# A change to a kernel

A Trainium2 kernel in Tile for eight cores. Each change is traced through the code before it is run; then its result is given, and at the end why.

## The inputs

From the reference program:

~~~python
kernel_name = 'mk_seq_postln_d1_jaxref_r4_ce2c85'
~~~

The reference program's inputs, by name, type and shape, before any split over the cores:

~~~text
L0_attn_x: bfloat16 [1, 4096, 256]
L0_attn_W_in: bfloat16 [1024, 256]
L0_attn_W_conv: bfloat16 [512, 1, 4]
L0_attn_b_conv: bfloat16 [512]
L0_attn_W_dt: bfloat16 [512, 512]
L0_attn_b_dt: bfloat16 [512]
L0_attn_W_B: bfloat16 [16, 512]
L0_attn_W_C: bfloat16 [16, 512]
L0_attn_A_log: bfloat16 [512, 16]
L0_attn_W_out: bfloat16 [256, 512]
L0_ffn_router_weight: bfloat16 [32, 256]
L0_ffn_e_score_bias: bfloat16 [32]
L0_ffn_gate_up_proj: bfloat16 [32, 256, 256]
L0_ffn_down_proj: bfloat16 [32, 256, 128]
L0_ffn_shared_gate_w: bfloat16 [256, 256]
L0_ffn_shared_up_w: bfloat16 [256, 256]
L0_ffn_shared_down_w: bfloat16 [256, 256]
~~~

## The kernel

This version passes the check below.

~~~python
from contextlib import nullcontext
import ml_dtypes
import numpy as np
from concourse import mybir
import concourse.bass as bass
F = mybir.dt.float32
B = mybir.dt.bfloat16
ALU = mybir.AluOpType
AF = mybir.ActivationFunctionType
GROUPS = [list(range(8))]
NJ = 4
ALL = ("core_a", "core_b", "hbm")
def input_shard_spec():
    return {"L0_ffn_gate_up_proj": (ALL, None, None), "L0_ffn_down_proj": (ALL, None, None)}
def _consts():
    k = np.arange(128)
    ident = np.eye(128, dtype=np.float32)
    ysel = np.zeros((128, 4, 32), np.float32)
    for g in range(4):
        ysel[:, g, :] = (8 * g + k[:, None] // 16) == np.arange(32)[None, :]
    sel = np.zeros((128, 8, 128), np.float32)
    for g in range(8):
        sel[:, g, :] = (k[:, None] % 64) == (8 * g + k[None, :] // 16)
    mask = np.ones((8, NJ), np.float32)
    mask[0, 0] = 0.0
    return ident, ysel.reshape(128, -1), sel.reshape(128, -1).astype(ml_dtypes.bfloat16), mask
def _weave(main, sides):
    live = [[g, at, rate, 0.0] for g, at, rate in sides]
    for i, _ in enumerate(main):
        for s in live:
            if i >= s[1] and s[0] is not None:
                s[3] += s[2]
                while s[3] >= 1.0 and s[0] is not None:
                    s[3] -= 1.0
                    if next(s[0], "end") == "end":
                        s[0] = None
    rest = [s[0] for s in live if s[0] is not None]
    while rest:
        rest = [g for g in rest if next(g, "end") != "end"]
class _InOrder:
    def __init__(self, tc, eng):
        self.tc, self.eng, self.on = tc, eng, False
    def __getattr__(self, name):
        fn = getattr(self.eng, name)
        def call(*a, **k):
            r = fn(*a, **k)
            if self.on:
                self.tc.keep_in_program_order(r)
            return r
        return call
def kernel(tc, ins, outs):
    nc = tc.nc
    V, G, S, P = (_InOrder(tc, e) for e in (nc.vector, nc.gpsimd, nc.scalar, nc.tensor))
    Y = nc.sync
    I = {k.replace("L0_", ""): v for k, v in ins.items()}
    x = I["attn_x"]
    out = outs[0]
    ident_c, ysel_c, sel_c, mask_c = _consts()
    ident_d = nc.inline_tensor(ident_c, name="c_ident")
    ysel_d = nc.inline_tensor(ysel_c, name="c_ysel")
    sel_d = nc.inline_tensor(sel_c, name="c_sel")
    mask_d = nc.inline_tensor(mask_c, name="c_mask")
    with (
        tc.sbuf_pool(name="w", bufs=1) as wp,
        tc.sbuf_pool(name="st", bufs=2) as st,
        tc.sbuf_pool(name="fr", bufs=1) as fr,
        tc.sbuf_pool(name="sc", bufs=3) as sc,
        tc.sbuf_pool(name="bk", bufs=1) as bk,
        tc.psum_pool(name="py", bufs=1) as py,
        tc.psum_pool(name="pd", bufs=2) as pd,
        tc.psum_pool(name="pm", bufs=4) as pm,
        tc.psum_pool(name="pa", bufs=1) as pa,
    ):
        wz = wp.tile([128, 128], B, name="wz")
        V.memset(wz[:], 0.0)
        wu = py.tile([128, 128], F, name="wu", tag="yp")
        for _ in range(40):
            P.matmul(wu[:], wz[:], wz[:], start=True, stop=True)
        identf = wp.tile([128, 128], F, name="identf")
        S.dma_start(out=identf[:], in_=ident_d[:])
        win_n = st.tile([128, 4, 256], B, name="win_n", tag="gn", bufs=2)
        wi = I["attn_W_in"][:, :].rearrange("(c p) h -> p c h", p=128)
        S.dma_start(out=win_n[:], in_=wi[:, 0:4])
        warm = wp.tile([128, 1], F, name="warm")
        S.activation(warm[:], wz[:, 0:1], AF.Tanh)
        pid = Y.partition_id()
        xn = wp.tile([128, NJ, 256], B, name="xn")
        x4 = x[0].rearrange("(j r p) h -> r p j h", j=NJ, r=8)
        xsrc = x4[bass.ds(pid, 1)].rearrange("a p j h -> (a p) j h")
        Y.dma_start(out=xn[:, 0:1], in_=xsrc[:, 0:1])
        xh = wp.tile([NJ, 3, 256], B, name="xh")
        xf = x[0]
        xm = xf.rearrange("(m i) h -> m i h", i=128)[:, 125:128, :]
        Y.dma_start(out=xh[1:NJ], in_=xm[bass.ds(pid + 7, 3, 8)])
        Y.dma_start(out=xh[0:1], in_=xf[bass.ds(((pid + 7) % 8) * 128 + 125, 3), :].unsqueeze(0))
        mk = wp.tile([NJ, 1], F, name="mk")
        Y.dma_start(out=mk[:], in_=mask_d[bass.ds(pid, 1), :].rearrange("a p -> p a"))
        Y.dma_start(out=xn[:, 1:NJ], in_=xsrc[:, 1:NJ])
        wconv = wp.tile([128, 4, 4], B, name="wconv")
        S.dma_start(out=wconv[:], in_=I["attn_W_conv"][:, 0, :].rearrange("(b p) k -> p b k", p=128))
        wdt_n = st.tile([128, 4, 512], B, name="wdt_n", tag="gn4", bufs=1)
        S.dma_start(out=wdt_n[:], in_=I["attn_W_dt"][:, :].rearrange("(c p) h -> p c h", p=128))
        brow = wp.tile([1, 2, 512], B, name="brow")
        Y.dma_start(out=brow[:, 0, :], in_=I["attn_b_conv"][:].unsqueeze(0))
        Y.dma_start(out=brow[:, 1, :], in_=I["attn_b_dt"][:].unsqueeze(0))
        wbc_n = st.tile([32, 512], B, name="wbc_n", bufs=1)
        Y.dma_start(out=wbc_n[0:16, :], in_=I["attn_W_B"][:, :])
        Y.dma_start(out=wbc_n[16:32, :], in_=I["attn_W_C"][:, :])
        alog = wp.tile([8, 128], B, name="alog")
        al = I["attn_A_log"][:, :].flatten().rearrange("(b s a q) -> s b a q", b=4, s=8, a=2)
        for a_ in range(2):
            Y.dma_start(out=alog[4 * a_:4 * a_ + 4, :], in_=al[bass.ds(pid, 1), :, a_, :].rearrange("s b q -> (s b) q"))
        sel = wp.tile([128, 8, 128], B, name="sel")
        Y.dma_start(out=sel[:], in_=sel_d[:, :].rearrange("p (g m) -> p g m", g=8))
        winz_n = st.tile([128, 4, 256], B, name="winz_n", tag="gn", bufs=2)
        Y.dma_start(out=winz_n[:], in_=wi[:, 4:8])
        ident = wp.tile([128, 128], B, name="ident")
        V.tensor_copy(ident[:], identf[:])
        ev = [0]
        def evac(dst, src):
            ev[0] += 1
            if ev[0] % 2:
                V.tensor_copy(dst, src)
            else:
                S.copy(dst, src)
        def tbank():
            return pm.tile([128, 8, 128], B, name="tb", tag="mm")
        winT = wp.tile([128, 2, 2, 512], B, name="winT")
        def prep_win(half, src):
            t = tbank()
            for k in range(2):
                for c in range(4):
                    P.transpose(t[:, 4 * k + c, :], src[:, c, 128 * k:128 * k + 128], ident[:])
            t = t[:].rearrange("p (k c) m -> p k c m", k=2)
            o = winT[:, half].rearrange("p k (c m) -> p k c m", c=4)
            S.copy(o[:, :, 0:2], t[:, :, 0:2])
            (S.copy if half else V.tensor_copy)(o[:, :, 2:4], t[:, :, 2:4])
        xT = wp.tile([128, 2, NJ, 131], B, name="xT")
        def prep_x(j0, j1):
            t = tbank()
            for j in range(j0, j1):
                for k in range(2):
                    P.transpose(t[:, 4 * k + j, :], xn[:, j, 128 * k:128 * k + 128], ident[:])
            V.tensor_copy(xT[:, :, j0:j1, 3:131], t[:].rearrange("p (k j) m -> p k j m", k=2)[:, :, j0:j1])
        prep_x(0, 1)
        prep_win(0, win_n)
        def widen(parts):
            t = pm.tile([128, 4, 128], F, name="tw", tag="mm")
            for slot, part in enumerate(parts):
                n = part.shape[0]
                P.matmul(t[:, slot, :], part, ident[0:n, :], start=True, stop=True)
            return t
        V.tensor_scalar(xh[:], xh[:], mk[:], None, ALU.mult)
        for k in range(2):
            t = widen([xh[:, i, 128 * k:128 * k + 128] for i in range(3)])
            evac(xT[:, k, :, 0:3], t[:, 0:3, 0:NJ].rearrange("p i j -> p j i"))
        wcf = wp.tile([128, 4, 4], F, name="wcf")
        V.tensor_copy(wcf[:], wconv[:])
        dg = wp.tile([128, 4, 4, 128], B, name="dg")
        for b in range(4):
            for k in range(4):
                (V if k < 2 else G).tensor_scalar(dg[:, b, k, :], ident[:], wcf[:, b, k:k + 1], None, ALU.mult)
        wdtT = wp.tile([128, 4, 512], B, name="wdtT")
        wbcT = wp.tile([128, 4, 2, 8, 16], B, name="wbcT")
        def prep_front():
            for cc in range(2):
                t = tbank()
                for c2 in range(2):
                    for o in range(4):
                        ci = 2 * cc + c2
                        P.transpose(t[:, 4 * c2 + o, :], wdt_n[:, o, 128 * ci:128 * ci + 128], ident[:])
                evac(wdtT[:, 2 * cc:2 * cc + 2, :].rearrange("p c (o m) -> p (c o) m", o=4), t[:])
            t = widen([wbc_n[:, 128 * c:128 * c + 128] for c in range(4)])
            for i in range(2):
                (V.tensor_copy if i else S.copy)(wbcT[:, :, i], t[:, 0:4, 16 * i:16 * i + 16].unsqueeze(2).to_broadcast([128, 4, 8, 16]))
        V.tensor_scalar(brow[:, 1, :], brow[:, 1, :], 2.0, None, ALU.mult)
        ones1 = wp.tile([1, 128], B, name="ones1")
        V.memset(ones1[:], 1.0)
        mhalf = wp.tile([128, 1], F, name="mhalf")
        V.memset(mhalf[:], -0.5)
        aneg = wp.tile([128, 8], F, name="aneg")
        def prep_late():
            t = widen([alog[:]])
            S.activation(aneg[:], t[:, 0, 0:8], AF.Exp)
            V.tensor_scalar(aneg[:], aneg[:], -1.0, None, ALU.mult)
        last = {"hC": None, "exp": None, "silu": None}
        def after(ins):
            return tc.issue_after(ins) if ins is not None else nullcontext()
        recvs, bcs = [], []
        def front(j):
            xi2 = fr.tile([128, 2, 4, 131], B, name="xi2", tag="xi2")
            xi_hi, xi_lo = xi2[:, 0], xi2[:, 1]
            for b2 in range(2):
                ps = pm.tile([128, 2, 256], F, name="xi_ps", tag="mm")
                for b in range(2):
                    bb = 2 * b2 + b
                    for k in range(2):
                        P.matmul(ps[:, b, 0:131], winT[:, 0, k, 128 * bb:128 * bb + 128], xT[:, k, j, :],
                                 start=(k == 0), stop=(k == 1))
                S.copy(xi_hi[:, 2 * b2:2 * b2 + 2, :], ps[:, :, 0:131])
                V.tensor_tensor(xi_lo[:, 2 * b2:2 * b2 + 2, :], ps[:, :, 0:131], xi_hi[:, 2 * b2:2 * b2 + 2, :], ALU.subtract)
            yield
            if j == 0:
                prep_x(1, NJ)
                prep_front()
            ca = pm.tile([128, 4, 128], F, name="ca", tag="mm")
            for b in range(4):
                P.matmul(ca[:, b, :], brow[:, 0, 128 * b:128 * b + 128], ones1[:], start=True, stop=False)
                for q, xi in enumerate((xi_hi, xi_lo)):
                    for k in range(4):
                        P.matmul(ca[:, b, :], dg[:, b, k, :], xi[:, b, k:k + 128], start=False, stop=(q == 1 and k == 3))
            if j == 0:
                for _ in range(30):
                    P.matmul(wu[:], wz[:], wz[:], start=True, stop=True)
            th = fr.tile([128, 4, 128], F, name="th", tag="xi2")
            with after(last["exp"] if j == 1 else None):
                S.activation(th[:], ca[:], AF.Tanh, scale=0.5)
            yield
            u2 = fr.tile([128, 4, 128], F, name="u2")
            V.scalar_tensor_tensor(u2[:], th[:], 1.0, ca[:], ALU.add, ALU.mult)
            uh = fr.tile([128, 4, 128], B, name="uh")
            ul = fr.tile([128, 4, 128], B, name="ul")
            V.tensor_copy(uh[:], u2[:])
            (G if j else V).tensor_tensor(ul[:], u2[:], uh[:], ALU.subtract)
            yield
            dtp = pm.tile([128, 4, 128], F, name="dtp", tag="mm")
            for b in range(4):
                P.matmul(dtp[:, b, :], brow[:, 1, 128 * b:128 * b + 128], ones1[:], start=True, stop=False)
                for q, uu in enumerate((uh, ul)):
                    for c in range(4):
                        P.matmul(dtp[:, b, :], wdtT[:, c, 128 * b:128 * b + 128], uu[:, c, :], start=False, stop=(q == 1 and c == 3))
            pay = fr.tile([128, 2, 4, 128], F, name="pay")
            pays = fr.tile([128, 2, 4, 128], B, name="pays")
            S.activation(pay[:, 0], dtp[:], AF.Softplus, scale=0.5)
            S.copy(pays[:, 0], pay[:, 0])
            bcp = pm.tile([128, 2, 128], F, name="bcp", tag="mm")
            for i in range(2):
                for q, uu in enumerate((uh, ul)):
                    for c in range(4):
                        P.matmul(bcp[:, i, :], wbcT[:, c, i].rearrange("p d n -> p (d n)"), uu[:, c, :], start=(q == 0 and c == 0), stop=(q == 1 and c == 3))
            bcm = fr.tile([128, 2, 128], F, name="bcm")
            S.copy(bcm[:], bcp[:])
            yield
            V.scalar_tensor_tensor(pay[:, 1], u2[:], 0.125, pay[:, 0], ALU.mult, ALU.mult)
            (G if j else V).tensor_tensor(pays[:, 1], pay[:, 0], pays[:, 0], ALU.subtract)
            yield
            made[j] = (pay, pays, bcm)
            if j == 0:
                prep_late()
            yield
        made = {}
        recvw = fr.tile([128, 8, 128], F, name="recvw")
        def send(j):
            pay, pays, bcm = made.pop(j)
            rdt = fr.tile([128, 8, 128], B, name="rdt", bufs=2)
            rw = recvw[64 * (j % 2):64 * (j % 2) + 64]
            bce = fr.tile([128, 8, 256], F, name="bce", bufs=2)
            with tc.collective(replica_groups=GROUPS, shared_outs=[rdt[:], rw, bce[:]], sems=3, stream="f") as cc:
                s0, s1, s2 = cc.sems
                rr = "R (S p) b f -> S (b p) R f"
                n2 = cc.remote_dma_broadcast_einops(rw, pay[:, 1], remote_sem=s2, rearrange=rr)
                n0 = 0
                for q in range(2):
                    n0 += cc.remote_dma_broadcast_einops(rdt[64 * q:64 * q + 64], pays[:, q], remote_sem=s0, rearrange=rr)
                n1 = cc.remote_dma_broadcast_einops(bce[:], bcm[:].rearrange("p i f -> p (i f)"), remote_sem=s1, repeat="R p f -> S p R f")
                cc.wait_inc(s2, n2, acquire=[rw])
                cc.wait_inc(s0, n0, acquire=[rdt[:]])
                cc.wait_inc(s1, n1, acquire=[bce[:]])
            recv = (rdt, rw)
            recvs.append(recv)
            bcs.append(bce)
            yield
        hl = [wp.tile([128, 8], F, name=f"hl{i}") for i in range(2)]
        yrs = []
        UNITS = [(j, (0, 1)) for j in range(NJ)]
        PIECES = [(u, g, hf) for u, (j, hfs) in enumerate(UNITS) for g in (0, 4, 1, 5, 2, 6, 3, 7) for hf in hfs]
        def load(i):
            u, g, hf = PIECES[i]
            rdt, rw = recvs[UNITS[u][0]]
            rr = slice(4 * hf, 4 * hf + 4)
            dB = sc.tile([128, 512], F, name="dB", bufs=7)
            src = rw[8 * g:8 * g + 8, rr, :].rearrange("p r f -> p (r f)")
            Y.dma_start(out=dB[:], in_=src.unsqueeze(1).to_broadcast([8, 16, 512]))
            ps = pd.tile([128, 512], F, name="sp")
            P.matmul(ps[:], sel[:, g, :], rdt[:, rr, :].rearrange("p r f -> p (r f)"), start=True, stop=True)
            dA = sc.tile([128, 512], F, name="dA", bufs=7)
            ac = 4 * (g % 2) + g // 2
            last["exp"] = S.activation(dA[:], ps[:], AF.Exp, scale=aneg[:, ac:ac + 1]).ins
            return dA, dB
        def on_pool(i):
            return i >= 16 and i % 4 == 3
        def mul(i, dB):
            u, g, hf = PIECES[i]
            d1 = dB[:].rearrange("p (r f) -> p r f", r=4)
            bc = bcs[UNITS[u][0]][:].rearrange("p r (k f) -> p r k f", k=2)
            (G if on_pool(i) else V).tensor_tensor(d1, d1, bc[:, 4 * hf:4 * hf + 4, 0, :], ALU.mult)
        ysel = wp.tile([128, 4, 32], F, name="ysel")
        Y.dma_start(out=ysel[:], in_=ysel_d[:, :].rearrange("p (a m) -> p a m", m=32))
        def scan():
            n = len(PIECES)
            ahead = [load(i) for i in range(5)]
            for i in range(4):
                if i < 2 or on_pool(i):
                    mul(i, ahead[i][1])
            hcs, due, batches = [], [], []
            for i, (u, g, hf) in enumerate(PIECES):
                j, hfs = UNITS[u]
                nt = 64 * len(hfs)
                rr = slice(4 * hf, 4 * hf + 4)
                if i + 5 < n:
                    ahead.append(load(i + 5))
                if i + 4 < n and on_pool(i + 4):
                    mul(i + 4, ahead[i + 4][1])
                if i + 2 < n and not on_pool(i + 2):
                    mul(i + 2, ahead[i + 2][1])
                dA, dB = ahead[i]
                if g == 0 and hf == hfs[0]:
                    yp = py.tile([128, 512], F, name="yp", tag="yp")
                    ysb = sc.tile([64, 8, nt], F, name="ysb", tag="ysb", bufs=1)
                if hf == hfs[0]:
                    init = hl[(u + 1) % 2][:, g:g + 1] if u else 0.0
                h = sc.tile([128, 512], F, name="h", bufs=3)
                V.tensor_tensor_scan(h[:], dA[:], dB[:], init, ALU.mult, ALU.add)
                init = h[:, 511:512]
                bc = bcs[j][:].rearrange("p r (k f) -> p r k f", k=2)
                hC = sc.tile([128, 512], F, name="hC", bufs=6)
                last["hC"] = G.tensor_tensor(hC[:].rearrange("p (r f) -> p r f", r=4), h[:].rearrange("p (r f) -> p r f", r=4), bc[:, rr, 1, :], ALU.mult).ins
                if hf == hfs[-1] and u < len(UNITS) - 1:
                    G.tensor_copy(hl[u % 2][:, g:g + 1], h[:, 511:512])
                hcs.append((g, hf, hC))
                if i % 4 == 3:
                    batches.append((i + (1 if i < n - 1 else 0), yp, hcs))
                    hcs = []
                if batches and i == batches[0][0]:
                    reduce(*batches.pop(0)[1:])
                if due and i == due[0][0]:
                    due.pop(0)[1]()
                if g == 7 and hf == hfs[-1]:
                    ends = unit_end(u, yp, ysb)
                    due += [(i + 1, ends[0]), (i + 2, ends[1])]
                yield
            for _, fn in due:
                fn()
        def reduce(yp, hcs):
            for g_, hf_, hC_ in hcs:
                r0 = 64 * hf_ + 32 * (g_ // 4)
                P.matmul(yp[r0:r0 + 32, :], ysel[:, g_ % 4, :], hC_[:], start=(g_ % 4 == 0), stop=(g_ % 4 == 3))
        def unit_end(u, yp, ysb):
            def copy():
                S.copy(ysb[:, 0:4, :], yp[0:64, :].rearrange("p (r f) -> p r f", r=4))
                S.copy(ysb[:, 4:8, :], yp[64:128, :].rearrange("p (r f) -> p r f", r=4))
            def send():
                yr = bk.tile([128, 4, 128], F, name="yr", tag="yr", bufs=1)
                with tc.collective(replica_groups=GROUPS, shared_outs=[yr[:]], sems=1, stream="y") as cc:
                    (s0,) = cc.sems
                    n0 = cc.remote_dma_broadcast_einops(yr[:], ysb[:], remote_sem=s0, rearrange="R (b p) S f -> S (R p) b f", sizes={"p": 16})
                    cc.wait_inc(s0, n0, acquire=[yr[:]])
                yrs.append(yr)
            return copy, send
        wall = [wp.tile([128, 8, 768], B, name=f"wall{e}") for e in range(4)]
        wsh = wp.tile([128, 2, 768], B, name="wsh")
        woutT = wp.tile([128, 4, 256], B, name="woutT")
        rT = wp.tile([128, 2, 128], B, name="rT")
        ebias = wp.tile([128, 32], F, name="ebias")
        def prep_moe():
            gn = st.tile([128, 4, 2, 256], B, name="gn", tag="gn4", bufs=1)
            Y.dma_start(out=gn[:], in_=I["ffn_gate_up_proj"][:, :, :].rearrange("e (c p) h -> p e c h", p=128))
            dn = st.tile([128, 4, 2, 128], B, name="dn", tag="gn", bufs=2)
            Y.dma_start(out=dn[:], in_=I["ffn_down_proj"][:, :, :].rearrange("e (c p) i -> p e c i", p=128))
            prep_win(1, winz_n)
            wout_n = st.tile([128, 2, 512], B, name="wout_n", tag="gn", bufs=2)
            Y.dma_start(out=wout_n[:], in_=I["attn_W_out"][:, :].rearrange("(c p) h -> p c h", p=128))
            rt_n = st.tile([32, 256], B, name="rt_n", bufs=1)
            Y.dma_start(out=rt_n[:], in_=I["ffn_router_weight"][:, :])
            ebias_b = st.tile([128, 32], B, name="ebias_b", bufs=1)
            Y.dma_start(out=ebias_b[:], in_=I["ffn_e_score_bias"][:].partition_broadcast(128))
            sd_n = st.tile([128, 2, 256], B, name="sd_n", tag="wbc_n", bufs=1)
            Y.dma_start(out=sd_n[:], in_=I["ffn_shared_down_w"][:, :].rearrange("(c p) h -> p c h", p=128))
            own = st.tile([128, 4, 768], B, name="own", bufs=1)
            yield
            def own_copy(e):
                t = tbank()
                for c in range(2):
                    for k in range(2):
                        P.transpose(t[:, 2 * c + k, :], gn[:, e, c, 128 * k:128 * k + 128], ident[:])
                    P.transpose(t[:, 4 + c, :], dn[:, e, c, :], ident[:])
                S.copy(own[:, e, :], t[:, 0:6, :].rearrange("p q m -> p (q m)"))
            def own_send(e):
                with after(last["hC"]), tc.collective(replica_groups=GROUPS, shared_outs=[wall[e][:]], sems=1, stream=f"w{e}") as cc:
                    (s0,) = cc.sems
                    n0 = cc.remote_dma_broadcast_einops(wall[e][:], own[:, e, :], remote_sem=s0, repeat="R p f -> S p R f")
                    cc.wait_inc(s0, n0, acquire=[wall[e][:]])
            own_copy(0)
            own_send(0)
            yield
            own_copy(1)
            yield
            own_copy(2)
            yield
            own_copy(3)
            own_send(1)
            yield
            sg_n = st.tile([128, 2, 2, 256], B, name="sg_n", tag="gn4", bufs=1)
            Y.dma_start(out=sg_n[:, 0], in_=I["ffn_shared_gate_w"][:, :].rearrange("(c p) h -> p c h", p=128))
            Y.dma_start(out=sg_n[:, 1], in_=I["ffn_shared_up_w"][:, :].rearrange("(c p) h -> p c h", p=128))
            t = tbank()
            for b in range(4):
                for c in range(2):
                    P.transpose(t[:, 2 * b + c, :], wout_n[:, c, 128 * b:128 * b + 128], ident[:])
            S.copy(woutT[:].rearrange("p b (c m) -> p (b c) m", c=2), t[:])
            t = widen([rt_n[:, 128 * k:128 * k + 128] for k in range(2)])
            S.copy(rT[:], t[:, 0:2, :])
            V.tensor_copy(ebias[:], ebias_b[:])
            for _ in range(5):
                yield
            own_send(2)
            yield
            t = tbank()
            for i in range(2):
                for c in range(2):
                    for k in range(2):
                        P.transpose(t[:, 4 * i + 2 * c + k, :], sg_n[:, c, i, 128 * k:128 * k + 128], ident[:])
            S.copy(wsh[:, :, 0:512], t[:].rearrange("p (e q) m -> p e (q m)", e=2))
            t = tbank()
            for i in range(2):
                for c in range(2):
                    P.transpose(t[:, 2 * i + c, :], sd_n[:, c, 128 * i:128 * i + 128], ident[:])
            S.copy(wsh[:, :, 512:768], t[:, 0:4, :].rearrange("p (e q) m -> p e (q m)", e=2))
            yield
            yield
            own_send(3)
            yield
        def ln_stats(r, nt):
            stt = bk.tile([nt, 6], F, name="bst", tag="bst")
            V.bn_stats(stt[:], r[:])
            mv = bk.tile([nt, 2], F, name="bmv", tag="bmv")
            V.bn_aggr(mv[:], stt[:])
            ve = bk.tile([nt, 1], F, name="ve", tag="ve")
            V.tensor_scalar(ve[:], mv[:, 1:2], 1e-5, None, ALU.add)
            rs = bk.tile([nt, 1], F, name="rs", tag="rs")
            G.tensor_tensor(rs[:], ve[:], mhalf[0:nt], ALU.pow)
            return mv, rs
        def ln_apply(r, st_, o):
            mv, rs = st_
            V.tensor_scalar(o[:], r[:], mv[:, 0:1], rs[:], ALU.subtract, ALU.mult)
        def back_z(u):
            j, hfs = UNITS[u]
            nt = 64 * len(hfs)
            xTu = xT[:, :, j, 3:131]
            zp = pm.tile([128, 4, nt], F, name="zp", tag="mm")
            for b in range(4):
                for k in range(2):
                    P.matmul(zp[:, b, :], winT[:, 1, k, 128 * b:128 * b + 128], xTu[:, k], start=(k == 0), stop=(k == 1))
            tz = bk.tile([128, 4, nt], F, name="tz", tag="tz", bufs=1)
            S.activation(tz[:], zp[:], AF.Tanh, scale=0.5)
            yield
            sz = st.tile([128, 4, nt], F, name="sz", tag="gn", bufs=2)
            V.scalar_tensor_tensor(sz[:], tz[:], 1.0, zp[:], ALU.add, ALU.mult)
            szs[u] = sz
            yield
        szs = {}
        def back(u):
            j, hfs = UNITS[u]
            nt = 64 * len(hfs)
            xnu = xn[:, j, :]
            final = u == len(UNITS) - 1
            yr, sz = yrs[u], szs[u]
            g2 = bk.tile([128, 4, nt], F, name="g2", tag="tz", bufs=1)
            V.tensor_tensor(g2[:], yr[:], sz[:], ALU.mult)
            gh = bk.tile([128, 4, nt], B, name="gh", tag="gh")
            gl = bk.tile([128, 4, nt], B, name="gl", tag="gl")
            S.copy(gh[:], g2[:])
            yield
            V.tensor_tensor(gl[:], g2[:], gh[:], ALU.subtract)
            op = pm.tile([nt, 256], F, name="op", tag="mm")
            n = 0
            for gg in (gh, gl):
                for b in range(4):
                    P.matmul(op[:], gg[:, b, :], woutT[:, b, :], start=(n == 0), stop=(n == 7))
                    n += 1
            yield
            r = bk.tile([nt, 256], F, name="r", tag="r", bufs=2)
            V.scalar_tensor_tensor(r[:], op[:], 0.5, xnu, ALU.mult, ALU.add)
            ln1 = ln_stats(r, nt)
            yield
            yield
            x1 = bk.tile([nt, 256], F, name="x1", tag="x1", bufs=2)
            ln_apply(r, ln1, x1)
            xtp = pm.tile([128, 2, nt], F, name="xtp", tag="mm")
            for k in range(2):
                P.transpose(xtp[:, k, :], x1[:, 128 * k:128 * k + 128], identf[0:nt, 0:nt])
            xth = bk.tile([128, 2, nt], B, name="xth", tag="xth", bufs=2)
            xtl = bk.tile([128, 2, nt], B, name="xtl", tag="xtl", bufs=2)
            yield
            S.copy(xth[:], xtp[:])
            yield
            V.tensor_tensor(xtl[:], xtp[:], xth[:], ALU.subtract)
            lgw = pm.tile([nt, 128], F, name="lg", tag="mm")
            lg = lgw[:, 0:32]
            n = 0
            for xx in (xth, xtl):
                for k in range(2):
                    P.matmul(lgw[:], xx[:, k, :], rT[:, k, :], start=(n == 0), stop=(n == 3))
                    n += 1
            yield
            ORDER = (0, 1, 2, 3, 4, 5, 6, 7, 8)
            live = {}
            def stage_a(i):
                q = ORDER[i]
                ne = 4 if q < 8 else 2
                W = wall[q // 2][:, 4 * (q % 2):4 * (q % 2) + 4] if q < 8 else wsh
                gp = pm.tile([128, 4, nt], F, name="gp", tag="mm")
                up = pm.tile([128, 4, nt], F, name="up", tag="mm")
                for c, pt in enumerate((gp, up)):
                    for e in range(ne):
                        for k in range(2):
                            o_ = 256 * c + 128 * k
                            P.matmul(pt[:, e, :], W[:, e, o_:o_ + 128], xth[:, k, :], start=(k == 0), stop=(k == 1))
                if final and i >= 3:
                    tu = sc.tile([128, 2, 4, nt], B, name="tul", tag="hC", bufs=6)
                else:
                    tu = bk.tile([128, 3, 4, nt], B, name="tu", bufs=3)
                S.activation(tu[:, 0, 0:ne], gp[:, 0:ne], AF.Silu if final else AF.Copy)
                if not final:
                    S.activation(tu[:, 2, 0:ne], gp[:, 0:ne], AF.Tanh, scale=0.5)
                    S.activation(tu[:, 1, 0:ne], up[:, 0:ne], AF.Copy, scale=0.5)
                elif final and i > 3 and i % 2:
                    V.tensor_copy(tu[:, 1, 0:ne], up[:, 0:ne])
                else:
                    S.copy(tu[:, 1, 0:ne], up[:, 0:ne])
                live[i] = (q, ne, W, tu)
            def stage_w(i):
                q, ne, W, tu = live[i]
                if q < 8:
                    (G if i % 4 else V).tensor_tensor(tu[:, 1], tu[:, 1], wbc[:, q], ALU.mult)
            def stage_m(i):
                q, ne, W, tu = live[i]
                V.tensor_tensor(tu[:, 0, 0:ne], tu[:, 0, 0:ne], tu[:, 1, 0:ne], ALU.mult)
                if not final:
                    V.tensor_tensor(tu[:, 2, 0:ne], tu[:, 2, 0:ne], tu[:, 0, 0:ne], ALU.mult)
            def stage_c(i):
                q, ne, W, tu = live.pop(i)
                halves = (0,) if final else (0, 2)
                for v in halves:
                    for e in range(ne):
                        P.matmul(acc[:], tu[:, v, e, :], W[:, e, 512:768], start=(i == 0 and v == 0 and e == 0),
                                 stop=(i == 8 and v == halves[-1] and e == ne - 1))
            def small(name, w=1):
                return bk.tile([nt, w], F, name=name, tag=name, bufs=2)
            mx = small("mx")
            V.reduce_max(mx[:], lg, axis=mybir.AxisListType.X)
            nmx = small("nmx")
            V.tensor_scalar(nmx[:], mx[:], -1.0, None, ALU.mult)
            pe_ = small("pe_", 32)
            sm = small("sm")
            S.activation(pe_[:], lg, AF.Exp, bias=nmx[:], accum_out=sm[:])
            stage_a(0)
            yield
            rc = small("rc")
            V.reciprocal(rc[:], sm[:])
            co = small("co", 32)
            V.scalar_tensor_tensor(co[:], pe_[:], rc[:], ebias[0:nt, :], ALU.mult, ALU.add)
            t8 = small("t8", 8)
            V.max(t8[:], co[:])
            ws = small("ws", 32)
            wsum = small("wsum")
            V.scalar_tensor_tensor(ws[:], co[:], t8[:, 5:6], pe_[:], ALU.is_ge, ALU.mult, accum_out=wsum[:])
            V.tensor_scalar(wsum[:], wsum[:], rc[:], 1e-12, ALU.mult, ALU.max)
            rw = small("rw")
            V.reciprocal(rw[:], wsum[:])
            wb = bk.tile([nt, 32], B, name="wb", tag="wb")
            V.tensor_scalar(wb[:], ws[:], rw[:], rc[:], ALU.mult, ALU.mult)
            stage_a(1)
            if final:
                stage_a(2)
                stage_a(3)
            yield
            wtp = pm.tile([32, nt], B, name="wtp", tag="mm")
            P.transpose(wtp[:], wb[:], ident[0:nt, 0:nt])
            wt = bk.tile([32, nt], B, name="wt", tag="wt")
            S.copy(wt[:], wtp[:])
            wbc = st.tile([128, 8, 4, 128], B, name="wbc", tag="own", bufs=1)
            def spread(q):
                wps = pm.tile([128, 4, nt], F, name="wps", tag="mm")
                for r_ in range(4):
                    ex = 4 * (4 * (q % 2) + r_) + q // 2
                    P.matmul(wps[:, r_, :], ident[0:32, ex:ex + 1].to_broadcast([32, 128]), wt[:], start=True, stop=True)
                return wps
            if not final:
                stage_a(2)
            yield
            acc = pa.tile([nt, 256], F, name="acc", tag="acc")
            if final:
                for i in range(4, 9):
                    stage_a(i)
                    yield
                for i in range(9):
                    stage_m(i)
                    q, ne, W, tu = live[i]
                    if q < 8:
                        wps = spread(q)
                        V.tensor_tensor(tu[:, 0], tu[:, 0], wps[:], ALU.mult)
                    stage_c(i)
                    yield
            else:
                for q in range(8):
                    S.copy(wbc[:, q], spread(q)[:])
                    if q in (2, 4):
                        stage_w(q // 2 - 1)
                    if q % 2:
                        yield
                for i in range(9):
                    stage_m(i)
                    stage_c(i)
                    if i + 3 < 9:
                        stage_a(i + 3)
                    if i + 2 < 9:
                        stage_w(i + 2)
                    yield
            r2 = bk.tile([nt, 256], F, name="r2", tag="r", bufs=2)
            V.tensor_tensor(r2[:], acc[:], x1[:], ALU.add)
            ln2 = ln_stats(r2, nt)
            yield
            yield
            o = bk.tile([nt, 256], B, name="o", tag="o")
            ln_apply(r2, ln2, o)
            yield
            og = st.tile([nt, 8, 256], B, name="og", tag="gn4", bufs=1)
            with tc.collective(replica_groups=GROUPS, shared_outs=[og[:]], sems=1, stream="o") as cc:
                (s0,) = cc.sems
                n0 = cc.remote_dma_broadcast_einops(og[:], o[:], remote_sem=s0, repeat="R p f -> S p R f")
                cc.wait_inc(s0, n0, acquire=[og[:]])
            t0 = 1024 * j + 512 * hfs[0]
            Y.dma_start(out=out[0, t0:t0 + 8 * nt, :].rearrange("(r p) h -> p r h", r=8), in_=og[:])
            yield
        for _ in front(0):
            pass
        for _ in send(0):
            pass
        sides = [(front(1), 0, 1.0), (send(1), 7, 1.0), (prep_moe(), 0, 1.0)]
        sides += [(front(2), 9, 1.0), (send(2), 16, 1.0), (front(3), 17, 1.0), (send(3), 32, 1.0)]
        sides += [(back_z(u), 16 * u + 10, 0.5) for u in range(NJ)]
        sides += [(back(u), 16 * (u + 1) + 3, 1.5) for u in range(NJ - 1)]
        sides.append((back(NJ - 1), 64, 1.0))
        _weave(scan(), sides)
~~~

## The check

Each version is built for the chip and then run in the instruction-level simulator with its race detector on. The run must end, and the outputs must be finite and agree with the reference within bounds. A version can fail by a data race, a semaphore race, a deadlock, NaN or inf, wrong values, a read of memory that it has not written, or a refusal by the build. The simulator fills memory that was never written with NaN and refuses most reads of bytes that still belong to an earlier tile. Tile gives a tile its slot at its first write; tiles of one tag take their slots in the order in which the code first writes them, while other ready work may be reordered; a deadlock over slots is found when the kernel is built.

## Change 1, to the kernel above

~~~diff
--- before.py
+++ after.py
@@ -298,7 +298,7 @@
         Y.dma_start(out=ysel[:], in_=ysel_d[:, :].rearrange("p (a m) -> p a m", m=32))
         def scan():
             n = len(PIECES)
-            ahead = [load(i) for i in range(5)]
+            ahead = [load(i) for i in range(4)]
             for i in range(4):
                 if i < 2 or on_pool(i):
                     mul(i, ahead[i][1])
@@ -307,8 +307,8 @@
                 j, hfs = UNITS[u]
                 nt = 64 * len(hfs)
                 rr = slice(4 * hf, 4 * hf + 4)
-                if i + 5 < n:
-                    ahead.append(load(i + 5))
+                if i + 4 < n:
+                    ahead.append(load(i + 4))
                 if i + 4 < n and on_pool(i + 4):
                     mul(i + 4, ahead[i + 4][1])
                 if i + 2 < n and not on_pool(i + 2):
@@ -640,6 +640,6 @@
         sides = [(front(1), 0, 1.0), (send(1), 7, 1.0), (prep_moe(), 0, 1.0)]
         sides += [(front(2), 9, 1.0), (send(2), 16, 1.0), (front(3), 17, 1.0), (send(3), 32, 1.0)]
         sides += [(back_z(u), 16 * u + 10, 0.5) for u in range(NJ)]
-        sides += [(back(u), 16 * (u + 1) + 3, 1.5) for u in range(NJ - 1)]
+        sides += [(back(u), 16 * (u + 1) + 4, 1.0) for u in range(NJ - 1)]
         sides.append((back(NJ - 1), 64, 1.0))
         _weave(scan(), sides)
~~~

### Trace

1. Hunks in order.
 - `ahead = [load(i) for i in range(4)]`: the preload drops from 5 to 4 pieces. It touches tags `dA`/`dB` (7 slots), `sp` (2 PSUM slots) and the indexing of `ahead`.
 - `if i + 4 < n: ahead.append(load(i + 4))`: lookahead 4, same tags, plus reads of `recvs`, `recvw` and `rdt`.
 - `back(u)` starts at `16*(u+1)+4` at rate 1.0 instead of +3 at 1.5. It touches every tag in `back`, and pools `pm` (4 slots) and `pa` (1 slot).

2. Can `ahead` be indexed past its end? After the append at trip i it holds i+5 entries, so `ahead[i + 4]` exists. Trip 0 has 5. Trip 59 loads piece 63; trips 60 to 63 load nothing, and the guard `i + 4 < n` also stops `mul`. Preloop `mul` uses 0 and 1, and `mul(i + 2)` covers 2 onward once each. Pool pieces (19, 23, ...) are multiplied at i+4, right after their load. Every piece is multiplied exactly once before its scan.

3. Are received buffers present? `load(16)` now runs at trip 12; `send(1)` appends `recvs[1]` after trip 7. `load(32)` is at trip 28 against trip 16, and `load(48)` at trip 44 against trip 32. In the other direction, `send(2)` overwrites half 0 of `recvw` after trip 16, and `load(15)` is recorded at trip 11. `send(3)` follows trip 32, and `load(31)` is at trip 27. Old data is read before it is overwritten in code order.

4. `last["exp"]` for `front(1)`: `th` is recorded at trip 1, so the edge now goes to piece 5 instead of 6. That Exp needs `sp`, `dA` and `aneg`, none of which waits for `th` of j=1. No cycle.

5. Do `yrs[u]` and `szs[u]` exist? `unit_end` for unit u puts its send at trip 16u+17, and `back(u)` starts at 16u+20. `back_z` at rate 0.5 steps at 16u+11 and 16u+13. For u=3, the leftover `due` calls run when the scan ends, before the `rest` loop. All are present.

6. Step count of a non-final `back`: 8 = `stage_a(0)`, 9 and 10 = the next two, 11–14 spreads, 15–23 the expert loop, 24 `r2`, 26 `o`, 27 the send, then the end: 28 calls. `back(0)` fills trips 20–47, `back(1)` 36–63, and `back(2)` does 12 steps in trips 52–63. Earlier overlap was small; now the stagger is 16 steps, and 12 between `back(2)` and `back(3)` in `rest`.

7. Single-slot tags at stagger 16. `wbc`: written from step 11, last `stage_w` at step 20; the successor's step 11 meets step 27. `acc`: steps 15–24; the successor's 15 meets 31. `wb`/`wt`: 9–14 against 25 and later. `gh`/`gl`/`g2`: 1–2 against 17. The layer-norm tiles: 3–5 and 24–26; the successor's 3–5 meet 19–21, its step 8 meets 24. `og` at 27: trips 46 and 62. Nothing overlaps.

8. Two-slot tags. `x1` lives steps 5–24: at `back(2)` step 5 (trip 56) `x1` of `back(0)` ended at trip 43. `r` alternates: r of `back(1)` dies by trip 40, before `r2` of `back(0)` at trip 43. Two live at most.

9. Stagger 12 in `rest`: does `back(3)` collide over `tu`, 3 slots? Its `stage_a(0)` is recorded beside `back(2)` step 20, when `tu` 6, 7 and 8 are live. So that activation waits for `stage_c(6)`, recorded one step later. Is this a cycle? `stage_c(6)` needs `tu` 6, `wbc`, `acc` and `wall`, nothing from `back(3)`. The waiting `gp`/`up` hold two `mm` slots, but `back(2)` asks for no `mm` tile after `stage_a(8)` in step 20. Pieces 7 and 8 free the next two slots alike. A wait, not a cycle.

10. The remaining `rest` tags: final `acc` is written at `back(3)` step 16, after `back(2)` step 24 (beside step 12). `xtp` and `lg` interleave with `stage_a(5..8)`; their readers depend on `xth`, `xtl` and `pe_`, which have two slots. Final `tul` reuses `hC` after all scan reductions.

11. Operands, shapes and engines are unchanged, and each collective keeps its stream's order on all cores. The riskiest new access is `back(3)`'s first `tu` write, closed by `stage_c(i)` of `back(2)` needing nothing later. The forecast is a pass, with residual doubt on slot scheduling.

Verdict before the run: it passes the check (chance of passing: 87 in 100).

### Result

The version passed the check.

## Why change 1 passed

A near version deadlocked:

~~~text
concourse.bass_interp.DeadlockException: Deadlock detected!
Tile bmv_3120 (needed by I-3121, InstBNStatsAggregate from kernel.py::46) is waiting for a slot of tag 'bmv' (without tag= or offset=, a tile's tag is its name) of pool 'bk' (bufs=1); all of that tag's slots are held by bmv_3104.
If the tiles on a line above must be live at the same time, raise bufs= for their tag or give some of them another tag.
Core 0, ins I-3123, InstTensorScalarPtr from kernel.py::46 deadlocked waiting for instruction I-3121, InstBNStatsAggregate from kernel.py::46 to complete in instruction I-3123
[cut]
~~~

From that version to this one:

~~~diff
--- before.py
+++ after.py
@@ -299,5 +299,5 @@
         def scan():
             n = len(PIECES)
-            ahead = [load(i) for i in range(5)]
+            ahead = [load(i) for i in range(4)]
             for i in range(4):
                 if i < 2 or on_pool(i):
@@ -308,6 +308,6 @@
                 nt = 64 * len(hfs)
                 rr = slice(4 * hf, 4 * hf + 4)
-                if i + 5 < n:
-                    ahead.append(load(i + 5))
+                if i + 4 < n:
+                    ahead.append(load(i + 4))
                 if i + 4 < n and on_pool(i + 4):
                     mul(i + 4, ahead[i + 4][1])
@@ -641,6 +641,5 @@
         sides += [(front(2), 9, 1.0), (send(2), 16, 1.0), (front(3), 17, 1.0), (send(3), 32, 1.0)]
         sides += [(back_z(u), 16 * u + 10, 0.5) for u in range(NJ)]
-        sides += [(back(u), 16 * (u + 1) + 3, 1.5) for u in range(NJ - 1)]
+        sides += [(back(u), 16 * (u + 1) + 4, 1.0) for u in range(NJ - 1)]
         sides.append((back(NJ - 1), 64, 1.0))
-        V.on = True
         _weave(scan(), sides)
~~~

The easiest break is a one-slot layer-norm tag: `mv` has tag `bmv` in `bk`, bufs=1, filled in `ln_stats` and last read in `ln_apply` two calls later. In `back(0)` to `back(2)` these are calls 3 and 5, then 24 and 26.

The near version had `V.on = True` and rate 1.5 from trip `16 * (u + 1) + 3`. There `back(2)` gets trips 51 to 63, 13 × 1.5 = 19.5, so 19 calls. In the `rest` loop its call 24 falls in round 5, just ahead of call 5 of `back(3)`, which had filled `bmv` in round 3. Vector program order then puts the new `bn_aggr` ahead of the `ln_apply` that frees the slot. The message fits: `bmv_3120` waits, `bmv_3104` holds the only slot. It does not name the two `back` units, but no other pair meets this way: call 26 of `back(0)` and of `back(1)` is recorded before call 3 of the next unit.

This version has no `V.on = True`, so a ready `ln_apply` may go ahead of the blocked write. That alone protected the earlier passing kernel, which had the same rate and differs from the near version only by that line. The new rate also removes the overlap: `back(2)` makes 12 calls in trips 52 to 63, so its call 24 is in round 12 and call 3 to 5 of `back(3)` in rounds 3 to 5. At stagger 16 the units do not meet either. The rule is from the slot rules under "The check" and the message.

On a chip. No chip run of this version is shown, and a pass in the simulator leaves that open.

The trace in hindsight. Steps 6 and 7 hold: the recount gives 28 calls, trips 20–47 and 36–63, and layer-norm spans 3–5 and 24–26 that do not meet at stagger 16. One gap remains: step 7 tests those tiles only at stagger 16, and steps 9 and 10 leave them out for the `rest` loop, where the near version failed. At stagger 12 the successor's 3–5 meets 15–17, and 24–26 meets 12–14, so they are clear. The trace also did not note that Vector instructions stay reorderable because `self.on` remains False. The pass settles the slot doubt of step 11, and the `tu` wait of step 9 as no cycle. Steps 2 to 4 on the shorter lookahead recount correctly.

To carry over. When interleaving rates change, recount which calls of neighbouring units fall between the write and the last read of each one-slot tag, the drain loop after the main generator included, and check whether the engine that must free the slot is held in program order.
